# A change to a kernel

A Trainium2 kernel in raw Bass. Each change is traced through the code before it is run; then its result is given, and at the end why.

## The inputs

From the reference program:

~~~python
kernel_name = 'mk_seq_preln_d1_jaxref_r8_029e04'
~~~

The reference program's inputs, by name, type and shape:

~~~text
L0_attn_hidden_states: float32 [2, 2048, 128]
L0_attn_qkv_w: float32 [3072, 128]
L0_attn_z_w: float32 [1024, 128]
L0_attn_b_w: float32 [8, 128]
L0_attn_a_w: float32 [8, 128]
L0_attn_conv_w: float32 [3072, 1, 4]
L0_attn_dt_bias: float32 [8]
L0_attn_A_log: float32 [8]
L0_attn_norm_w: float32 [128]
L0_attn_out_w: float32 [128, 1024]
L0_ffn_W_router: float32 [128, 8]
L0_ffn_b_router: float32 [8]
L0_ffn_W1: float32 [8, 128, 512]
L0_ffn_b1: float32 [8, 512]
L0_ffn_W2: float32 [8, 512, 128]
L0_ffn_b2: float32 [8, 128]
~~~

## The kernel

This version passes the check below. Parts that the changes do not touch are left out, as marked.

~~~python
import concourse.bass as bass
from concourse import mybir
from contextlib import ExitStack
import numpy as np
def preln_delta_moe_kernel(nc, x_in, qkv_t, z_t, ab_t, conv_w, dt_bias, a_log, norm_w, out_t,
                           router_w, router_b, w1, b1, w2, b2, eye, parity_eye, low_tri, keep_in, out):
    F32, F16, I32 = mybir.dt.float32, mybir.dt.float16, mybir.dt.int32
    ALU, ACT, AX = mybir.AluOpType, mybir.ActivationFunctionType, mybir.AxisListType
    ds = bass.ds
    B, T, D = x_in.shape
    H = ab_t.shape[1] // 2
    C = 128
    NCH = B * T // C
    GC = 2
    GT = GC * C
    NG = NCH // GC
    NT = qkv_t.shape[1] // 128
    TAPS = conv_w.shape[2]
    PAD = TAPS - 1
    W = GT + PAD
    U = 2
    HU = H // U
    BLK = 32
# ... lines 24 to 28 left out
    WSCALE = 64.0
    RING = 4
    ctx = ExitStack()
    with ctx:
        ctx.enter_context(nc.allow_non_contiguous_dma("layout of blocks"))
        def sb(name, shape, dt=F32):
            return ctx.enter_context(nc.sbuf_tensor(name, shape, dt))
        def sem(name):
            return ctx.enter_context(nc.semaphore(name))
        xn_hi = sb("xn_hi", [128, B, PAD + T], F16)
        xn_lo = sb("xn_lo", [128, B, PAD + T], F16)
        wq_hi = sb("wq_hi", [128, NT * 128], F16)
        wq_lo = sb("wq_lo", [128, NT * 128], F16)
        wz_hi = sb("wz_hi", [128, H * 128], F16)
        wz_lo = sb("wz_lo", [128, H * 128], F16)
# ... lines 44 to 49 left out
        keep = sb("keep", [128, NG])
# ... lines 51 to 56 left out
        neg_acum = sb("neg_acum", [128, NCH, H])
        kq = sb("kq", [128, 2, 2, H, GT])
        kT = [kq[:, p, 0] for p in range(2)]
        qT = [kq[:, p, 1] for p in range(2)]
        xres = sb("xres", [128, GC, D])
        vT = sb("vT", [128, H, GT])
# ... lines 63 to 69 left out
        alpha_b, acum_b = part(0, 0), part(0, 1)
        Nm, AT = part(1, 0), part(1, 1)
        kd, V = part(2, 0), part(2, 1)
        R, zg = part(3, 0), part(3, 1)
        beta_d = sb("beta_d", [128, H, C])
        decay = sb("decay", [128, GC, H, C])
        kd_scale = sb("kd_scale", [128, GC, H])
        a_end = sb("a_end", [128, GC, H])
        blkN = sb("blkN", [128, BLK, BLK])
# ... lines 79 to 92 stand in the diff
        bst_t = sb("bst_t", [128, TW, 6])
        mv_t = sb("mv_t", [128, TW, 2])
        ssq4 = GTs[:, 6, :].rearrange("p (a b) -> p a b", a=4)
        mx = sb("mx", [128, 2, TW])
        cmp = beta_d[:, 0:4, :].rearrange("p a b -> p (a b)").rearrange("p (k a b c) -> p k a b c", k=2, a=TW, b=NE)
        wts = GTs[:, 7, 0:TW * NE].rearrange("p (a b) -> p a b", b=NE)
        rw = sb("rw", [128, NE])
# ... lines 100 to 110 left out
        zrow = AT[:, 0, 6, :]
        alpha_t = kd[:, 0, 0:2, :].rearrange("p a b -> p (a b)")
        tmp = [kd[:, 1, 2 * i:2 * i + 2, :].rearrange("p a b -> p (a b)") for i in range(4)]
        par_eye32 = AT[:, 1, 0:4, :].rearrange("p h c -> p (h c)").rearrange("p (a b) -> p a b", b=BLK)
        xn = V[:, 0, 0:TW, :]
        bst = bst_t[:, :, :]
        mv = mv_t[:, :, :]
        pj = [ctx.enter_context(nc.psum_tensor(f"pj{i}", [128, 512], F32)) for i in range(2)]
# ... lines 119 to 124 stand in the diff
        scr_acum = nc.dram_tensor("scr_acum", (B, 128, C), F32, kind="Internal").ap()
        scr_x2 = nc.dram_tensor("scr_x2", (128, NCH, D), F32, kind="Internal").ap()
        scr_n = nc.dram_tensor("scr_n", (GC * NB * H, BLK, BLK), F32, kind="Internal").ap()
        scr_t = nc.dram_tensor("scr_t", (GC * NB * H, BLK, BLK), F32, kind="Internal").ap()
        alpha_rows = scr_alpha.rearrange("b (c h) t -> (b c) (h t)", h=H)
        acum_rows = scr_acum.rearrange("b (c h) t -> (b c) (h t)", h=H)
        def sems(names):
# ... lines 132 to 136 left out
        proj_ready, raw_ready, prod_ready, sum_ready, conv_mid, conv_done = sems(
            "proj_ready raw_ready prod_ready sum_ready conv_mid conv_done")
        alpha_in, acum_in = sems("alpha_in0 alpha_in1"), sems("acum_in0 acum_in1")
        (diag_ready, decay_done, kk_ready, n_ready, ktr_ready, kd_ready, scale_ready, kq_ready, at_ready, aq_ready,
         vtr_ready, v_ready, z_mm, z_tanh, zg_ready) = sems(
            "diag_ready decay_done kk_ready n_ready ktr_ready kd_ready scale_ready kq_ready at_ready aq_ready "
            "vtr_ready v_ready z_mm z_tanh zg_ready")
        (n_out, blk_in, inv_step, inv_done, t_out, t_in, rdiag, y32_mm, y32_sb, r32_mm, r32_sb, y64_mm, y64_sb,
         r64_mm, R_ready) = sems(
# ... lines 146 to 165 left out
        RSQ = 2 + 3 * 3
        HALVES = GC * U
        order = [H + h for h in range(H)] + list(range(H)) + [2 * H + h for h in range(H)]
        INV = 2 * BLK
        RMS = 1 + RSQ
        def woven(*lists):
            return [x[i] for i in range(max(map(len, lists))) for x in lists if i < len(x)]
        def tiles(n0, n1, fill=()):
            out, fill, slots = [], list(fill), 2 * (n1 - n0)
            per = -(-len(fill) // slots) if fill else 0
            for n in range(n0, n1):
                for k, step in enumerate((("first", n + 1), ("last", n))):
                    if k == 0:
                        out.append(("conv", n))
                    out += [step] + fill[:per]
                    fill = fill[per:]
            return out
        def inv(s0, s1):
# ... lines 184 to 198 stand in the diff
        ATANH = [f32n(1.0 / (2 * k + 1)) for k in range(9)]
        def column(g, c):
            return g * GT + (g // (NG // B)) * PAD + PAD + C * c
        def xflat(t):
            return t[:, :, :].rearrange("p b t -> p (b t)")
        def xtile(t, i):
            return xflat(t)[:, ds(i * (TW * C) + (i // (T // (TW * C))) * PAD + PAD, TW * C)]
        def bc(ap, shape):
            return ap.to_broadcast(shape)
# ... lines 208 to 223 left out
        def _(sp):
            for dst, src in ((ident, eye), (par_eye32, parity_eye), (tri, low_tri), (keep, keep_in),
# ... lines 226 to 229 left out
                sp.dma_start(dst[tuple(slice(None) for _ in dst.shape)], src).then_inc(s_const, 16)
# ... lines 231 to 285 left out
            def x2_store(g, c):
                sp.wait_ge(s_scr, 32)
                sp.wait_ge(x2_ready, g * GC + c + 2)
                sp.dma_start(scr_x2[:, ds(g * GC + c, 1), :].rearrange("p a d -> p (a d)"), xres[:, c, :]).then_inc(x2_out, 16)
# ... lines 290 to 313 left out
            sp.dma_start(rb[:, :], bc(router_b.rearrange("(o e) -> o e", o=1), [128, NE])).then_inc(f_small, 16)
# ... lines 315 to 317 left out
            with sp.Fori(0, NCH // TW) as i:
                sp.wait_ge(f_y, i * NE + NE + 1)
                sp.dma_start(yt[:, ds(i * TW, TW), :], x_sb[:, ds(i * TW, TW), :]).then_inc(f_out, 16)
            sp.wait_ge(f_out, 16 * (NCH // TW))
        @block.gpsimd
        def _(pool):
            nc.gpsimd.memset(T64[:, :, :, :], 0.0)
            nc.gpsimd.memset(R, 0.0)
            nc.gpsimd.memset(S[:, :, :, :], 0.0)
            nc.gpsimd.memset(xn_hi[:, :, 0:PAD], 0.0)
            nc.gpsimd.memset(xn_lo[:, :, 0:PAD], 0.0).then_inc(s_zero, 1)
# ... lines 329 to 335 stand in the diff
                        beta_d[:, :, :], bc(ident[:, :].rearrange("p (o c) -> p o c", o=1), [128, H, C]),
                        bc(beta[:, ds(a * GC + c, 1), :].rearrange("p o (h u) -> p (o h) u", u=1), [128, H, C]),
                        ALU.mult).then_inc(diag_ready, 1)
                def add(n):
                    pool.wait_ge(prod_ready, a * NT + n + 1)
                    nc.gpsimd.tensor_tensor(tapA[:, n % RING, :], tapA[:, n % RING, :], tapB[:, n % RING, :],
                                            ALU.add).then_inc(sum_ready, 1)
                for step, *arg in STEPS:
                    if step == "begin":
                        diag(0)
                        add(0)
                    elif step == "conv" and arg[0] + 1 < NT:
# ... lines 348 to 367 stand in the diff
            for dst, src in ((wq_hi[:, 0:2048], kflat), (wq_hi[:, 2048:3072], qflat[:, 0:1024]),
                             (wz_hi[:, :], qflat[:, 1024:2048]), (wab_hi[:, :], vflat[:, 0:16])):
                nc.scalar.activation(dst, src, ACT.Copy, scale=WSCALE).then_inc(s_whi, 1)
            act.wait_ge(s_const, 128)
            nc.scalar.activation(nexp_a[:, :], alog[:, :], ACT.Exp).then_inc(s_nexp, 1)
            with act.Fori(0, NCH // TW) as i:
                act.wait_ge(s_xt, i + 1)
                nc.scalar.activation(xtile(xn_hi, i), pj[0][:, :], ACT.Copy).then_inc(s_xhi, 1)
                act.wait_ge(s_ab, i + 1)
                nc.scalar.activation(ab[:, ds(i * TW, TW), :].rearrange("p a b -> p (a b)"), kx[0][:, 0:TW * 2 * H],
                                     ACT.Copy, scale=1.0 / WSCALE).then_inc(s_abc, 1)
            act.wait_ge(s_abc, NCH // TW)
            nc.scalar.activation(beta[:, :, :], ab[:, :, 0:H], ACT.Exp, scale=-1.0).then_inc(s_gate_e, 1)
            act.wait_ge(s_gate_u, 1)
            nc.scalar.activation(tmp[1], tmp[1], ACT.Exp, scale=-1.0).then_inc(s_gate_e, 1)
            act.wait_ge(s_g, 1)
            nc.scalar.activation(alpha_t, tmp[0], ACT.Exp, scale=-1.0).then_inc(s_alpha, 1)
            act.wait_ge(s_arow, 1)
            nc.scalar.activation(rows, pj[0][:, 0:256].rearrange("p (a b) -> p a b", a=2), ACT.Copy).then_inc(s_arow_sb, 1)
            act.wait_ge(s_ccol, 1)
            nc.scalar.activation(neg_acum[:, :, :].rearrange("p a b -> p (a b)"), pj[1][:, 0:256], ACT.Copy,
                                 scale=-1.0).then_inc(s_ncum, 1)
            act.sem_inc(gt_ready, HALVES)
            act.sem_inc(sq_done, U)
            def prepare(step, arg, a):
                def evacuate(n):
                    act.wait_ge(proj_ready, a * NT + n + 1)
                    act.wait_ge(conv_done, a * NT + n + 1)
                    nc.scalar.activation(raw[:, n % RING, 0:W], pj[n % 2][:, 0:W], ACT.Copy,
                                         scale=1.0 / WSCALE).then_inc(raw_ready, 1)
                def products(n):
                    t = order[n]
                    act.wait_ge(raw_ready, a * NT + n + 1)
                    nc.scalar.activation(tapB[:, n % RING, :], raw[:, n % RING, 2:2 + GT], ACT.Copy,
                                         scale=taps[:, t, 2:3])
                    nc.scalar.activation(tapA[:, n % RING, :], raw[:, n % RING, 3:3 + GT], ACT.Copy,
                                         scale=taps[:, t, 3:4]).then_inc(prod_ready, 1)
                if step == "begin":
                    evacuate(0)
                    evacuate(1)
                    products(0)
                elif step == "conv":
                    n, = arg
                    if n + 2 < NT:
                        evacuate(n + 2)
# ... lines 413 to 451 stand in the diff
                        act.wait_ge(u_mm, g * HALVES + U * c + u + 1)
                        nc.scalar.activation(Us[:, HU * u:HU * u + HU, :], heads(rc[u]), ACT.Copy).then_inc(u_ready, 1)
                elif step == "o":
                    c, = arg
                    for u in range(U):
                        act.wait_ge(o_mm, g * HALVES + U * c + u + 1)
                        act.wait_ge(sq_done, g * HALVES + U * c + u + U)
                        for h in range(HU):
# ... lines 460 to 462 left out
                elif step == "g":
                    c, = arg
                    for u in range(U):
                        act.wait_ge(gtr_mm, g * HALVES + U * c + u + 1)
                        nc.scalar.activation(GTs[:, HU * u:HU * u + HU, :], heads(kx[u]), ACT.Copy).then_inc(gt_ready, 1)
            def stages(g, a):
                for step, *arg in STEPS:
                    if g is not None:
                        finish(step, arg, g)
                    if a is not None:
                        prepare(step, arg, a)
# ... lines 474 to 479 left out
            for e in range(NE):
                act.wait_ge(f_w1raw, 16 * NE)
                nc.scalar.activation(w1_hi[:, e, :], w1raw[:, e, :], ACT.Copy, scale=WSCALE).then_inc(f_whi, 1)
            act.wait_ge(f_small, 64)
            with act.Fori(0, NCH // TW) as i:
                act.wait_ge(f_xt, i + 1)
                nc.scalar.activation(x2T[:, :], kx[0][:, :], ACT.Copy)
                nc.scalar.activation(x2_hi[:, :], kx[0][:, :], ACT.Copy).then_inc(f_xhi, 1)
                act.wait_ge(f_sub, i + 1)
                nc.scalar.activation(rt[2], rt[1], ACT.Exp).then_inc(f_exp, 1)
                for e in range(NE):
                    for f in range(NF):
# ... lines 492 to 494 left out
                        nc.scalar.activation(hbuf[:, e % 2, f, :], pj[f % 2][:, :], ACT.Relu, bias=b1_sb[:, e, f:f + 1],
                                             scale=1.0 / WSCALE).then_inc(f_relu, 1)
# ... lines 497 to 500 left out
        def _(dve):
# ... lines 502 to 536 left out
            with dve.Fori(0, NCH // TW) as i:
# ... lines 538 to 541 left out
                nc.vector.tensor_tensor(xtile(xn_lo, i), pj[0][:, :], xtile(xn_hi, i), ALU.subtract).then_inc(s_xlo, 1)
# ... lines 543 to 565 left out
            nc.vector.tensor_tensor(v3(tmp[0]), v3(tmp[0]),
                                    bc(nexp_a[:, :].rearrange("p (o h) -> p o h", o=1), [128, NCH, H]),
                                    ALU.mult).then_inc(s_g, 1)
# ... lines 569 to 574 left out
            nc.vector.tensor_tensor_scan(crow[:, 1, :], rows[:, 1, :], zrow, 1.0, ALU.mult, ALU.add).then_inc(s_crow, 1)
# ... lines 576 to 578 left out
            dve.sem_inc(decay_done, GC)
            dve.sem_inc(scale_ready, GC)
            dve.sem_inc(conv_done, RING)
            dve.sem_inc(zg_ready, HALVES)
            dve.sem_inc(inv_done, 1)
            dve.sem_inc(x2_ready, 1)
            dve.sem_inc(S_ready, U)
# ... lines 586 to 592 stand in the diff
                    n, = arg
                    dve.wait_ge(sum_ready, a * NT + n + 1)
                    nc.vector.scalar_tensor_tensor(out=tapB[:, n % RING, :], in0=raw[:, n % RING, 1:1 + GT],
                                                   scalar=taps[:, order[n], 1:2], in1=tapA[:, n % RING, :],
                                                   op0=ALU.mult, op1=ALU.add).then_inc(conv_mid, 1)
                elif step == "last":
                    n, = arg
                    dst = (kT[par], qT[par], vT)[n // H]
                    dve.wait_ge(conv_mid, a * NT + n + 1)
                    nc.vector.scalar_tensor_tensor(out=dst[:, n % H, :], in0=raw[:, n % RING, 0:GT],
                                                   scalar=taps[:, order[n], 0:1], in1=tapB[:, n % RING, :],
                                                   op0=ALU.mult, op1=ALU.add).then_inc(conv_done, 1)
                elif step == "scan":
# ... lines 606 to 608 left out
                    nc.vector.tensor_tensor_scan(decay[:, c, :, :].rearrange("p h c -> p (h c)"),
                                                 alpha_b[:, c, :, :].rearrange("p h c -> p (h c)"),
                                                 beta_d[:, :, :].rearrange("p h c -> p (h c)"),
                                                 0.0, ALU.mult, ALU.add).then_inc(decay_done, 1)
                elif step == "kk":
                    c, = arg
                    for u in range(U):
                        dve.wait_ge(kk_ready, a * HALVES + U * c + u + 1)
                        dve.wait_ge(decay_done, a * GC + c + 1 + GC)
                        nc.vector.tensor_tensor(half(Nm, c, u), heads(kx[u]), half(decay, c, u),
                                                ALU.mult).then_inc(n_ready, 1)
                elif step == "inv":
                    s, = arg
                    if s:
                        dve.wait_ge(inv_step, a * (INV - 1) + s)
# ... lines 624 to 628 left out
                    else:
                        j = BLK - 1 - s // 2
                        r0, wd = (j + 1) // 2, BLK - j
                        nr = BLK // 2 - r0
                        if s % 2 == 0:
                            ins = nc.vector.tensor_tensor(prod[:, 0:nr, 0:wd], blkT[:, r0:, j:],
                                                          bc(blkN[:, j:j + 1, j:], [128, nr, wd]), ALU.mult)
                        else:
                            ins = nc.vector.tensor_reduce(blkT[:, r0:, j:j + 1], prod[:, 0:nr, 0:wd], AX.X, ALU.add,
# ... lines 638 to 670 stand in the diff
                    for c in range(GC):
                        for b in range(NB):
                            r = slice(BLK * b, BLK * b + BLK)
                            ins = nc.vector.transpose(R[r, c, :, r], T64[r, c, :, r] if b < 2 else T32[r, c, :, :])
                        ins.then_inc(rdiag, 1)
                elif step == "ks":
                    c, = arg
                    for u in range(U):
                        dve.wait_ge(ks_mm, g * HALVES + U * c + u + 1)
                        dve.wait_ge(v_ready, g * HALVES + U * c + u + 1)
# ... lines 681 to 686 left out
                elif step == "sd":
                    c, = arg
                    for u in range(U):
                        dve.wait_ge(sd_mm, g * HALVES + U * c + u + 1)
# ... lines 691 to 696 left out
                        ins.then_inc(S_ready, 1)
                elif step == "rms":
                    c, s = arg
                    if s == 0:
                        dve.wait_ge(sq_done, g * HALVES + U * c + 2 + U)
                        ins = nc.vector.tensor_scalar(rs[:, 0, 0:H], ssq[:, :], 1.0 / C, 1e-6, ALU.mult, ALU.add)
                    else:
                        dve.wait_ge(rms_step, (g * GC + c) * RMS + s)
                        ins = rsqrt_step(s - 1, rs[:, 0, 0:H], rs[:, 1, 0:H], rs[:, 2, 0:H])
                    ins.then_inc(rms_step, 1)
                elif step == "g":
                    c, = arg
                    dve.wait_ge(rms_step, (g * GC + c) * RMS + RMS)
                    for u in range(U):
# ... lines 711 to 715 left out
                        ins.then_inc(g_ready, 1)
                elif step == "out":
                    c, = arg
                    dve.wait_ge(xres_in[c], g * 16 + 16)
                    dve.wait_ge(out_mm, g * GC + c + 1)
                    nc.vector.tensor_tensor(xres[:, c, :], ob[0][:, 0:D], xres[:, c, :], ALU.add).then_inc(x2_ready, 1)
            def stages(g, a, par):
                for step, *arg in STEPS:
# ... lines 724 to 730 stand in the diff
                stages(2 * i + 1, 2 * i + 2, 0)
            stages(NG - 2, NG - 1, 1)
            stages(NG - 1, None, 0)
            for e in range(NE):
                dve.wait_ge(f_whi, e + 1)
                nc.vector.scalar_tensor_tensor(out=w1_lo[:, e, :], in0=w1raw[:, e, :], scalar=WSCALE,
                                               in1=w1_hi[:, e, :], op0=ALU.mult, op1=ALU.subtract).then_inc(f_wlo, 1)
# ... lines 738 to 741 left out
            with dve.Fori(0, NCH // TW) as i:
# ... lines 743 to 746 left out
                nc.vector.tensor_tensor(x2_lo[:, :], kx[0][:, :], x2_hi[:, :], ALU.subtract).then_inc(f_xlo, 1)
# ... lines 748 to 753 left out
                nc.vector.tensor_tensor(df, lg, bc(col(mx[:, 0, :]), [128, TW, NE]), ALU.subtract).then_inc(f_sub, 1)
# ... lines 755 to 768 left out
                nc.vector.tensor_tensor(wts[:, :, :], wt, bc(col(mx[:, 1, :]), [128, TW, NE]), ALU.mult).then_inc(f_acc, 1)
# ... lines 770 to 774 left out
                for e in range(NE):
# ... lines 776 to 781 left out
                    py = rc[e % 2][:, :].rearrange("p (a b) -> p a b", b=D)
# ... lines 783 to 789 left out
        def _(pe):
            mm, tr = nc.tensor.matmul, nc.tensor.transpose
            def carry(o):
                mm(o, wab_hi[:, :], wab_hi[:, :], start=True, stop=True)
            pe.wait_ge(s_const, 128)
            pe.wait_ge(s_wsplit, 1)
            with pe.Fori(0, NCH // TW) as i:
# ... lines 797 to 801 left out
                for j in range(TW):
                    hi = xtile(xn_hi, i)[:, C * j:C * j + C]
                    lo = xtile(xn_lo, i)[:, C * j:C * j + C]
# ... lines 805 to 814 left out
            for b in range(B):
                ins = tr(pj[1][:, C * b:C * b + C], crow[:, b, :], ident[:, :])
            ins.then_inc(s_ccol, 1)
            pe.wait_ge(s_zero, 1)
            pe.wait_ge(s_ncum, 1)
            def wait_kx(step, c, u, g, a):
                k = KX_USES.index((step, c)) - 1
                while True:
# ... lines 823 to 829 stand in the diff
                                   + U * c0 + u + 1 + (HALVES if kind == "g" else 0))
                        return
                    k -= 1
            def prepare(step, arg, g, a, par):
                def project(n):
                    t = order[n]
                    if n >= 2:
                        pe.wait_ge(raw_ready, a * NT + n - 1)
                    else:
                        pe.wait_ge(zg_ready, a * HALVES + U * (GC - 1) + n + 1)
                    w = slice(128 * t, 128 * t + 128)
                    cols = ds(column(a, 0) - PAD, W)
# ... lines 842 to 844 left out
                    mm(o, wq_hi[:, w], xflat(xn_lo)[:, cols], start=False, stop=True).then_inc(proj_ready, 1)
                def by_head(c, u, lhs, rhs_, done, need):
                    pe.wait_ge(conv_done, a * NT + need + RING)
                    wait_kx(step, c, u, g, a)
                    for h in range(HU):
                        hh = HU * u + h
                        o = heads(kx[u])[:, h, :]
                        cs = slice(C * c, C * c + C)
                        if rhs_ is None:
                            ins = tr(o, lhs[:, hh, cs], ident[:, :])
                        else:
                            ins = mm(o, lhs[:, hh, cs], rhs_[:, hh, cs], start=True, stop=True)
                    ins.then_inc(done, 1)
                if step == "begin":
                    for n in range(3):
                        project(n)
                elif step == "conv" and arg[0] + 3 < NT:
                    project(arg[0] + 3)
                elif step == "kk":
# ... lines 864 to 935 stand in the diff
                        pe.wait_ge(S_ready, g * HALVES + U * c + u + 1)
                        for h in range(HU):
                            hh = HU * u + h
                            ins = mm(heads(rc[u])[:, h, :], kT[1 - par][:, hh, C * c:C * c + C], S[:, c, hh, :],
                                     start=True, stop=True)
                        ins.then_inc(ks_mm, 1)
                elif step == "u":
                    c, = arg
                    pe.wait_ge(R_ready, g * GC + c + 1)
                    for u in range(U):
                        pe.wait_ge(rhs_ready, g * HALVES + U * c + u + 1)
# ... lines 947 to 950 left out
                elif step == "sd":
                    c, = arg
                    for u in range(U):
                        pe.wait_ge(u_ready, g * HALVES + U * c + u + 1)
                        pe.wait_ge(kd_ready, g * HALVES + U * c + u + 1)
# ... lines 956 to 959 left out
                elif step == "o":
                    c, = arg
                    pe.wait_ge(aq_ready, g * GC + c + 1 + GC)
                    pe.wait_ge(R_ready, g * GC + GC)
                    pe.wait_ge(x2_ready, g * GC + c + 1)
                    for u in range(U):
                        pe.wait_ge(u_ready, g * HALVES + U * c + u + 1)
                        pe.wait_ge(at_ready, g * HALVES + U * c + u + 1)
                        pe.wait_ge(g_ready, g * HALVES + U * c + u + 1)
# ... lines 969 to 974 left out
                elif step == "g":
                    c, = arg
                    for u in range(U):
                        pe.wait_ge(g_ready, g * HALVES + U * c + u + 1 + U)
# ... lines 979 to 988 left out
            def stages(g, a, par):
                for step, *arg in STEPS:
                    if g is not None:
                        finish(step, arg, g, a, par)
                    if a is not None:
                        prepare(step, arg, g, a, par)
# ... lines 995 to 1044 left out
def kernel(**inputs):
# ... lines 1046 to 1049 left out
    NGROUPS, PER = 16, 8
    blk = 32
    par = np.zeros((2, 64, blk // 2, blk), np.float32)
# ... lines 1053 to 1055 left out
    keep = np.ones((128, NGROUPS), np.float32)
# ... lines 1057 to 1081 left out
    for name, v in laid:
        v = np.ascontiguousarray(v)
        arrays[f"in_{name}"] = v
        args.append(nc.dram_tensor(f"in_{name}", v.shape, mybir.dt.from_np(v.dtype), kind="ExternalInput").ap())
    shape = a["attn_hidden_states"].shape
    args.append(nc.dram_tensor("out_0", shape, mybir.dt.float32, kind="ExternalOutput").ap())
# ... lines 1088 to 1090 left out
~~~

## The check

Each version is built for the chip and then run in the instruction-level simulator with its race detector on. The run must end, and the outputs must be finite and agree with the reference within bounds. A version can fail by a data race, a semaphore race, a deadlock, NaN or inf, wrong values, a read of memory that it has not written, or a refusal by the build. The simulator fills memory that was never written with NaN and refuses most reads of bytes that still belong to an earlier tile.

## Change 1, to the kernel above

~~~diff
--- before.py
+++ after.py
@@ -79,14 +79,16 @@
         blkT = sb("blkT", [128, BLK // 2, BLK])
         T64 = sb("T64", [128, GC, H, 2 * BLK])
         T32 = T64[:, :, :, 0:BLK]
-        Y32 = sb("Y32", [128, H, BLK])
-        Y64 = sb("Y64", [128, H, 2 * BLK])
-        prod = Y64[:, :, :].rearrange("p a b -> p (a b)").rearrange("p (a b) -> p a b", b=BLK)
+        Y32 = [sb("Y32", [128, H, BLK])[:, :, :]]
+        Y64 = [sb("Y64", [128, H, 2 * BLK])[:, :, :]]
+        prod = Y64[0].rearrange("p a b -> p (a b)").rearrange("p (a b) -> p a b", b=BLK)
         S = sb("S", [128, 2, H, 128])
         rhs = sb("rhs", [128, H, C])
         Us = sb("Us", [128, H, C])
         G = sb("G", [128, H, C])
         GTs = sb("GTs", [128, H, C])
+        Y32.append(GTs[:, 4:6, :].rearrange("p a b -> p (a b)").rearrange("p (h c) -> p h c", h=H))
+        Y64.append(GTs[:, 0:4, :].rearrange("p a b -> p (a b)").rearrange("p (h c) -> p h c", h=H))
         ssq = sb("ssq", [128, H])
         nac = sb("nac", [128, GC, H])
         rs = sb("rs", [128, 4, H])
@@ -119,6 +121,7 @@
         kx = [ctx.enter_context(nc.psum_tensor(f"kx{i}", [128, 512], F32)) for i in range(2)]
         rc = [ctx.enter_context(nc.psum_tensor(f"rc{i}", [128, 512], F32)) for i in range(2)]
         ob = [ctx.enter_context(nc.psum_tensor(f"ob{i}", [128, 512], F32)) for i in range(2)]
+        merge_banks = [ob, kx]
         def heads(bank):
             return bank[:, :].rearrange("p (h c) -> p h c", h=HU)
         scr_alpha = nc.dram_tensor("scr_alpha", (B, 128, C), F32, kind="Internal").ap()
@@ -184,15 +187,16 @@
             return [("inv", s) for s in range(s0, s1)]
         def rms(c):
             return [("rms", c, s) for s in range(RMS)]
-        STEPS = ([("begin",)] + tiles(0, 4) + [("rdiag",), ("ks", 0), ("merge", 0, 0)] + tiles(4, 5) + [("merge", 0, 1)]
-                 + tiles(5, 6) + [("scan", 0), ("merge", 0, 2)] + tiles(6, 7) + [("merge", 0, 3)] + tiles(7, 8)
-                 + [("scan", 1), ("kk", 0), ("merge", 1, 0), ("u", 0)] + tiles(8, 9) + [("merge", 1, 1), ("sd", 0)]
-                 + tiles(9, 10) + [("merge", 1, 2)] + tiles(10, 11) + [("merge", 1, 3)] + [("kk", 1), ("ks", 1), ("o", 0)]
-                 + tiles(11, 13) + [("u", 1)] + tiles(13, 14, inv(0, 2) + rms(0)) + [("g", 0), ("sd", 1)]
-                 + tiles(14, 16, inv(2, 14)) + [("out", 0), ("o", 1)] + tiles(16, 19, inv(14, 32))
-                 + woven(rms(1), inv(32, 32 + RMS)) + [("g", 1)]
-                 + tiles(19, 24, inv(32 + RMS, INV)) + [("out", 1), ("scale",), ("ktr",), ("kq",), ("vtr",), ("z",)])
-        KX_USES = [(s, c) for s, *arg in STEPS if s in ("kk", "g", "ktr", "kq", "vtr") for c in (arg or range(GC))]
+        STEPS = ([("begin",)] + tiles(0, 2) + [("ks", 0)] + tiles(2, 3) + [("rdiag",), ("merge", 0)] + tiles(3, 4)
+                 + [("scan", 0)] + tiles(4, 5) + [("merge", 1)] + tiles(5, 7) + [("merge", 2)] + tiles(7, 8)
+                 + [("scan", 1), ("merge", 3)] + tiles(8, 9) + [("kk", 0), ("u", 0), ("kk", 1)] + tiles(9, 10)
+                 + [("sd", 0)] + tiles(10, 11) + [("scale", 0), ("ks", 1), ("o", 0)] + tiles(11, 12)
+                 + [("ktr", 0), ("u", 1)] + tiles(12, 14) + [("sd", 1)] + tiles(14, 15, inv(0, 2) + rms(0))
+                 + [("g", 0), ("scale", 1)] + tiles(15, 17, inv(2, 14)) + [("out", 0), ("o", 1), ("ktr", 1)]
+                 + tiles(17, 18, inv(14, 22)) + woven(rms(1), inv(22, 22 + RMS)) + [("g", 1)]
+                 + tiles(18, 20, inv(22 + RMS, 52)) + [("out", 1)] + tiles(20, 22, inv(52, INV))
+                 + [("z", 0), ("kq", 0)] + tiles(22, 23) + [("z", 1)] + tiles(23, 24) + [("kq", 1), ("vtr", 0), ("vtr", 1)])
+        KX_USES = [(s, c) for s, *arg in STEPS if s in ("kk", "g", "ktr", "kq", "vtr") for c in arg]
         KX_TAKEN = {"kk": n_ready, "ktr": kd_ready, "kq": at_ready, "vtr": v_ready, "g": gt_ready}
         RMS_STEPS = 1 + RSQ
         f32n = lambda v: float(np.float32(v))
@@ -329,7 +333,7 @@
             pool.sem_inc(aq_ready, GC)
             pool.wait_ge(s_const, 128)
             pool.wait_ge(s_g, 1)
-            def stages(a):
+            def stages(a, par):
                 def diag(c):
                     pool.wait_ge(decay_done, a * GC + c + GC)
                     nc.gpsimd.tensor_tensor(
@@ -348,20 +352,17 @@
                         add(arg[0] + 1)
                     elif step == "scan" and arg[0] == 0:
                         diag(1)
-            def scale_q(a, par):
-                for c in range(GC):
-                    pool.wait_ge(acum_in[c], a * 16 + 16)
-                    pool.wait_ge(kq_ready, a * HALVES + U * c + 2)
-                    qc = qT[par][:, :, C * c:C * c + C]
-                    nc.gpsimd.tensor_tensor(qc, qc, acum_b[:, c, :, :], ALU.mult).then_inc(aq_ready, 1)
-            stages(0)
-            scale_q(0, 0)
+                    elif step == "kq":
+                        c, = arg
+                        pool.wait_ge(acum_in[c], a * 16 + 16)
+                        pool.wait_ge(kq_ready, a * HALVES + U * c + 2)
+                        qc = qT[par][:, :, C * c:C * c + C]
+                        nc.gpsimd.tensor_tensor(qc, qc, acum_b[:, c, :, :], ALU.mult).then_inc(aq_ready, 1)
+            stages(0, 0)
             with pool.Fori(0, (NG - 1) // 2) as i:
-                for p in range(2):
-                    stages(2 * i + 1 + p)
-                    scale_q(2 * i + 1 + p, 1 - p)
-            stages(NG - 1)
-            scale_q(NG - 1, (NG - 1) % 2)
+                stages(2 * i + 1, 1)
+                stages(2 * i + 2, 0)
+            stages(NG - 1, 1)
         @block.scalar
         def _(act):
             act.wait_ge(s_wraw, 80)
@@ -413,39 +414,41 @@
                     if n + 1 < NT:
                         products(n + 1)
                 elif step == "vtr":
-                    for c in range(GC):
-                        for u in range(U):
-                            act.wait_ge(vtr_ready, a * HALVES + U * c + u + 1)
-                            nc.scalar.activation(V[:, c, HU * u:HU * u + HU, :], heads(kx[u]), ACT.Copy).then_inc(v_ready, 1)
+                    c, = arg
+                    for u in range(U):
+                        act.wait_ge(vtr_ready, a * HALVES + U * c + u + 1)
+                        nc.scalar.activation(V[:, c, HU * u:HU * u + HU, :], heads(kx[u]), ACT.Copy).then_inc(v_ready, 1)
                 elif step == "z":
-                    for c in range(GC):
-                        for u in range(U):
-                            act.wait_ge(z_mm, a * HALVES + U * c + u + 1)
-                            nc.scalar.activation(zg[:, c, HU * u:HU * u + HU, :], heads(pj[u]), ACT.Tanh,
-                                                 scale=0.5 / WSCALE).then_inc(z_tanh, 1)
+                    c, = arg
+                    for u in range(U):
+                        act.wait_ge(z_mm, a * HALVES + U * c + u + 1)
+                        nc.scalar.activation(zg[:, c, HU * u:HU * u + HU, :], heads(pj[u]), ACT.Tanh,
+                                             scale=0.5 / WSCALE).then_inc(z_tanh, 1)
             def finish(step, arg, g):
                 if step == "merge":
-                    c, hop = arg
-                    k = g * GC + c
-                    if hop == 0:
-                        act.wait_ge(y32_mm, k + 1)
-                        py = ob[0][:, 0:H * BLK].rearrange("p (h c) -> p h c", h=H)
-                        nc.scalar.activation(Y32[96:128, :, :], py[96:128], ACT.Copy)
-                        nc.scalar.activation(Y32[32:64, :, :], py[32:64], ACT.Copy).then_inc(y32_sb, 1)
-                    elif hop == 1:
-                        act.wait_ge(r32_mm, k + 1)
-                        pr = ob[1][:, 0:H * BLK].rearrange("p (h c) -> p h c", h=H)
-                        nc.scalar.activation(T64[32:64, c, :, 0:32], pr[32:64], ACT.Copy, scale=-1.0)
-                        nc.scalar.activation(R[64:96, c, :, 96:128], pr[64:96], ACT.Copy, scale=-1.0)
-                        nc.scalar.activation(R[0:32, c, :, 32:64], pr[0:32], ACT.Copy, scale=-1.0).then_inc(r32_sb, 1)
-                    elif hop == 2:
-                        act.wait_ge(y64_mm, k + 1)
-                        nc.scalar.activation(Y64[64:128, :, :], ob[0][64:128, :].rearrange("p (h c) -> p h c", h=H),
-                                             ACT.Copy).then_inc(y64_sb, 1)
-                    else:
-                        act.wait_ge(r64_mm, k + 1)
-                        nc.scalar.activation(R[0:64, c, :, 64:128], ob[1][0:64, :].rearrange("p (h c) -> p h c", h=H),
-                                             ACT.Copy, scale=-1.0).then_inc(R_ready, 1)
+                    hop, = arg
+                    for c in range(GC):
+                        k = g * GC + c
+                        y_bank, r_bank = merge_banks[c]
+                        if hop == 0:
+                            act.wait_ge(y32_mm, k + 1)
+                            py = y_bank[:, 0:H * BLK].rearrange("p (h c) -> p h c", h=H)
+                            nc.scalar.activation(Y32[c][96:128], py[96:128], ACT.Copy)
+                            nc.scalar.activation(Y32[c][32:64], py[32:64], ACT.Copy).then_inc(y32_sb, 1)
+                        elif hop == 1:
+                            act.wait_ge(r32_mm, k + 1)
+                            pr = r_bank[:, 0:H * BLK].rearrange("p (h c) -> p h c", h=H)
+                            nc.scalar.activation(T64[32:64, c, :, 0:32], pr[32:64], ACT.Copy, scale=-1.0)
+                            nc.scalar.activation(R[64:96, c, :, 96:128], pr[64:96], ACT.Copy, scale=-1.0)
+                            nc.scalar.activation(R[0:32, c, :, 32:64], pr[0:32], ACT.Copy, scale=-1.0).then_inc(r32_sb, 1)
+                        elif hop == 2:
+                            act.wait_ge(y64_mm, k + 1)
+                            nc.scalar.activation(Y64[c][64:128], y_bank[64:128, :].rearrange("p (h c) -> p h c", h=H),
+                                                 ACT.Copy).then_inc(y64_sb, 1)
+                        else:
+                            act.wait_ge(r64_mm, k + 1)
+                            nc.scalar.activation(R[0:64, c, :, 64:128], r_bank[0:64, :].rearrange("p (h c) -> p h c", h=H),
+                                                 ACT.Copy, scale=-1.0).then_inc(R_ready, 1)
                 elif step == "u":
                     c, = arg
                     for u in range(U):
@@ -586,7 +589,7 @@
             dve.sem_inc(g_ready, U)
             def half(t, c, u):
                 return t[:, c, HU * u:HU * u + HU, :]
-            def prepare(step, arg, a, par):
+            def prepare(step, arg, g, a, par):
                 if step == "begin":
                     step, arg = "first", [0]
                 if step == "first" and arg[0] < NT:
@@ -638,33 +641,35 @@
                                                           negate=True)
                     ins.then_inc(inv_step if s < INV - 1 else inv_done, 1)
                 elif step == "scale":
-                    for c in range(GC):
-                        dve.wait_ge(acum_in[c], a * 16 + 16)
-                        end = keep[:, ds(a, 1)] if c == GC - 1 else 1.0
-                        nc.vector.tensor_scalar(kd_scale[:, c, :], decay[:, c, :, C - 1], end, None, ALU.mult)
-                        nc.vector.tensor_scalar(a_end[:, c, :], acum_b[:, c, :, C - 1], end, None, ALU.mult)
-                        nc.vector.tensor_copy(nac[:, c, :], neg_acum[:, ds(a * GC + c, 1), :].rearrange("p a h -> p (a h)")
-                                              ).then_inc(scale_ready, 1)
+                    c, = arg
+                    if g is not None:
+                        dve.wait_ge(S_ready, g * HALVES + U * c + 2 + U)
+                    dve.wait_ge(acum_in[c], a * 16 + 16)
+                    end = keep[:, ds(a, 1)] if c == GC - 1 else 1.0
+                    nc.vector.tensor_scalar(kd_scale[:, c, :], decay[:, c, :, C - 1], end, None, ALU.mult)
+                    nc.vector.tensor_scalar(a_end[:, c, :], acum_b[:, c, :, C - 1], end, None, ALU.mult)
+                    nc.vector.tensor_copy(nac[:, c, :], neg_acum[:, ds(a * GC + c, 1), :].rearrange("p a h -> p (a h)")
+                                          ).then_inc(scale_ready, 1)
                 elif step == "ktr":
-                    for c in range(GC):
-                        for u in range(U):
-                            dve.wait_ge(ktr_ready, a * HALVES + U * c + u + 1)
-                            dve.wait_ge(scale_ready, a * GC + c + 1 + GC)
-                            sc = kd_scale[:, c, HU * u:HU * u + HU].rearrange("p (h o) -> p h o", o=1)
-                            nc.vector.tensor_tensor(half(kd, c, u), heads(kx[u]), bc(sc, [128, HU, C]),
-                                                    ALU.mult).then_inc(kd_ready, 1)
+                    c, = arg
+                    for u in range(U):
+                        dve.wait_ge(ktr_ready, a * HALVES + U * c + u + 1)
+                        dve.wait_ge(scale_ready, a * GC + c + 1 + GC)
+                        sc = kd_scale[:, c, HU * u:HU * u + HU].rearrange("p (h o) -> p h o", o=1)
+                        nc.vector.tensor_tensor(half(kd, c, u), heads(kx[u]), bc(sc, [128, HU, C]),
+                                                ALU.mult).then_inc(kd_ready, 1)
                 elif step == "kq":
-                    for c in range(GC):
-                        for u in range(U):
-                            dve.wait_ge(kq_ready, a * HALVES + U * c + u + 1)
-                            nc.vector.tensor_tensor(half(AT, c, u), heads(kx[u]), half(decay, c, u),
-                                                    ALU.mult).then_inc(at_ready, 1)
+                    c, = arg
+                    for u in range(U):
+                        dve.wait_ge(kq_ready, a * HALVES + U * c + u + 1)
+                        nc.vector.tensor_tensor(half(AT, c, u), heads(kx[u]), half(decay, c, u),
+                                                ALU.mult).then_inc(at_ready, 1)
                 elif step == "z":
-                    for c in range(GC):
-                        for u in range(U):
-                            dve.wait_ge(z_tanh, a * HALVES + U * c + u + 1)
-                            nc.vector.scalar_tensor_tensor(out=half(zg, c, u), in0=half(zg, c, u), scalar=1.0,
-                                                           in1=heads(pj[u]), op0=ALU.add, op1=ALU.mult).then_inc(zg_ready, 1)
+                    c, = arg
+                    for u in range(U):
+                        dve.wait_ge(z_tanh, a * HALVES + U * c + u + 1)
+                        nc.vector.scalar_tensor_tensor(out=half(zg, c, u), in0=half(zg, c, u), scalar=1.0,
+                                                       in1=heads(pj[u]), op0=ALU.add, op1=ALU.mult).then_inc(zg_ready, 1)
             def finish(step, arg, g):
                 if step == "rdiag":
                     dve.wait_ge(t_in, g * (16 * GC * NB) + 16 * GC * NB)
@@ -724,7 +729,7 @@
                     if g is not None:
                         finish(step, arg, g)
                     if a is not None:
-                        prepare(step, arg, a, par)
+                        prepare(step, arg, g, a, par)
             stages(None, 0, 0)
             with dve.Fori(0, (NG - 1) // 2) as i:
                 stages(2 * i, 2 * i + 1, 1)
@@ -823,7 +828,7 @@
                     kind, c0 = KX_USES[k]
                     if k < 0:
                         if g is not None:
-                            pe.wait_ge(v_ready, g * HALVES + U * c0 + u + 1)
+                            pe.wait_ge(R_ready, g * GC + GC)
                         return
                     if (g if kind == "g" else a) is not None:
                         pe.wait_ge(KX_TAKEN[kind], (g if kind == "g" else a) * HALVES
@@ -864,72 +869,72 @@
                     for u in range(U):
                         by_head(arg[0], u, kT[par], kT[par], kk_ready, H)
                 elif step == "ktr":
-                    for c in range(GC):
-                        for u in range(U):
-                            by_head(c, u, kT[par], None, ktr_ready, H)
+                    for u in range(U):
+                        by_head(arg[0], u, kT[par], None, ktr_ready, H)
                 elif step == "kq":
-                    for c in range(GC):
-                        for u in range(U):
-                            by_head(c, u, kT[par], qT[par], kq_ready, 2 * H)
+                    for u in range(U):
+                        by_head(arg[0], u, kT[par], qT[par], kq_ready, 2 * H)
                 elif step == "vtr":
-                    for c in range(GC):
-                        for u in range(U):
-                            by_head(c, u, vT, None, vtr_ready, 3 * H)
+                    for u in range(U):
+                        by_head(arg[0], u, vT, None, vtr_ready, 3 * H)
                 elif step == "z":
-                    for c in range(GC):
-                        for u in range(U):
-                            if c == 0:
-                                pe.wait_ge(raw_ready, a * NT + NT - 1 + u)
-                            else:
-                                pe.wait_ge(zg_ready, a * HALVES + U * (c - 1) + u + 1 + HALVES)
-                            cols = ds(column(a, c), C)
-                            hi, lo = xflat(xn_hi)[:, cols], xflat(xn_lo)[:, cols]
-                            w = slice(512 * u, 512 * u + 512)
-                            mm(pj[u][:, :], hi, wz_hi[:, w], start=True, stop=False)
-                            mm(pj[u][:, :], hi, wz_lo[:, w], start=False, stop=False)
-                            mm(pj[u][:, :], lo, wz_hi[:, w], start=False, stop=True).then_inc(z_mm, 1)
+                    c, = arg
+                    for u in range(U):
+                        if c == 0:
+                            pe.wait_ge(raw_ready, a * NT + NT - 1 + u)
+                        else:
+                            pe.wait_ge(zg_ready, a * HALVES + U * (c - 1) + u + 1 + HALVES)
+                        cols = ds(column(a, c), C)
+                        hi, lo = xflat(xn_hi)[:, cols], xflat(xn_lo)[:, cols]
+                        w = slice(512 * u, 512 * u + 512)
+                        mm(pj[u][:, :], hi, wz_hi[:, w], start=True, stop=False)
+                        mm(pj[u][:, :], hi, wz_lo[:, w], start=False, stop=False)
+                        mm(pj[u][:, :], lo, wz_hi[:, w], start=False, stop=True).then_inc(z_mm, 1)
             def merge(g, c, hop):
                 k = g * GC + c
+                y_bank, r_bank = merge_banks[c]
                 if hop == 0:
                     pe.wait_ge(t_in, g * (16 * GC * NB) + 16 * GC * NB)
                     pe.wait_ge(rdiag, k + 1)
                     if c == 0:
                         pe.wait_ge(x2_ready, k + 1)
                     else:
-                        pe.wait_ge(R_ready, k)
-                    carry(ob[0][0:2 * H, 0:2 * H])
-                    py = ob[0][:, 0:H * BLK].rearrange("p (h c) -> p h c", h=H)
+                        pe.wait_ge(v_ready, g * HALVES + HALVES)
+                    carry(y_bank[0:2 * H, 0:2 * H])
+                    py = y_bank[:, 0:H * BLK].rearrange("p (h c) -> p h c", h=H)
                     for h in range(H):
                         mm(py[32:64, h], Nm[0:32, c, h, 32:64], T64[0:32, c, h, 0:32], start=True, stop=True)
                         ins = mm(py[96:128, h], Nm[64:96, c, h, 96:128], T32[64:96, c, h, :], start=True, stop=True)
                     ins.then_inc(y32_mm, 1)
                 elif hop == 1:
                     pe.wait_ge(y32_sb, k + 1)
-                    pe.wait_ge(g_ready, g * HALVES + U)
-                    carry(ob[1][96:96 + 2 * H, 0:2 * H])
-                    pr = ob[1][:, 0:H * BLK].rearrange("p (h c) -> p h c", h=H)
+                    if c == 0:
+                        pe.wait_ge(g_ready, g * HALVES + U)
+                    carry(r_bank[96:96 + 2 * H, 0:2 * H])
+                    pr = r_bank[:, 0:H * BLK].rearrange("p (h c) -> p h c", h=H)
                     for h in range(H):
-                        mm(pr[0:32, h], Y32[32:64, h, :], R[32:64, c, h, 32:64], start=True, stop=True)
-                        mm(pr[32:64, h], R[32:64, c, h, 32:64], Y32[32:64, h, :], start=True, stop=True)
-                        ins = mm(pr[64:96, h], Y32[96:128, h, :], R[96:128, c, h, 96:128], start=True, stop=True)
+                        mm(pr[0:32, h], Y32[c][32:64, h, :], R[32:64, c, h, 32:64], start=True, stop=True)
+                        mm(pr[32:64, h], R[32:64, c, h, 32:64], Y32[c][32:64, h, :], start=True, stop=True)
+                        ins = mm(pr[64:96, h], Y32[c][96:128, h, :], R[96:128, c, h, 96:128], start=True, stop=True)
                     ins.then_inc(r32_mm, 1)
                 elif hop == 2:
                     pe.wait_ge(r32_sb, k + 1)
-                    carry(ob[0][0:2 * H, 0:2 * H])
-                    py = ob[0][64:128, :].rearrange("p (h c) -> p h c", h=H)
+                    carry(y_bank[0:2 * H, 0:2 * H])
+                    py = y_bank[64:128, :].rearrange("p (h c) -> p h c", h=H)
                     for h in range(H):
                         ins = mm(py[:, h], Nm[0:64, c, h, 64:128], T64[0:64, c, h, :], start=True, stop=True)
                     ins.then_inc(y64_mm, 1)
                 else:
                     pe.wait_ge(y64_sb, k + 1)
-                    carry(ob[1][96:96 + 2 * H, 0:2 * H])
-                    pr = ob[1][0:64, :].rearrange("p (h c) -> p h c", h=H)
+                    carry(r_bank[96:96 + 2 * H, 0:2 * H])
+                    pr = r_bank[0:64, :].rearrange("p (h c) -> p h c", h=H)
                     for h in range(H):
-                        ins = mm(pr[:, h], Y64[64:128, h, :], R[64:128, c, h, 64:128], start=True, stop=True)
+                        ins = mm(pr[:, h], Y64[c][64:128, h, :], R[64:128, c, h, 64:128], start=True, stop=True)
                     ins.then_inc(r64_mm, 1)
             def finish(step, arg, g, a, par):
                 if step == "merge":
-                    merge(g, *arg)
+                    for c in range(GC):
+                        merge(g, c, *arg)
                 elif step == "ks":
                     c, = arg
                     for u in range(U):
~~~

### Trace

1. Hunks in order.
   - Buffers: Y32 and Y64 become two-element lists. Copy 1 lies in GTs rows 4:6 and 0:4, and `prod` views Y64[0].
   - `merge_banks = [ob, kx]`.
   - STEPS is reordered. `merge` takes only a hop; scale, ktr, kq, vtr and z take a chunk; KX_USES follows.
   - Pool: the q scaling moves into a `kq` step, with `par` passed in.
   - ACT: vtr and z per chunk; merge loops over both chunks with their own banks.
   - DVE: scale, ktr, kq and z per chunk; scale gains a wait on S_ready.
   - PE: the first kx wait becomes R_ready; ktr, kq, vtr and z are per chunk; merge gets new banks and a v_ready wait.

2. Shapes. H = 8, from the 1024-column wz slices and `512 * u`. GTs[:,4:6,:] gives 256 = 8·32 elements and GTs[:,0:4,:] gives 512 = 8·64, so both rearranges are exact. GTs is allocated before the appends. `prod` from Y64[0] is [128,16,32]. `Y32[c][96:128]` slices an AP just as `py[96:128]` does. No new SBUF allocation is made.

3. Step lists. Tiles cover 0–2, 2–3, 3–4, 4–5, 5–7, 7–8, 8–9, 9–10, 10–11, 11–12, 12–14, 14–15, 15–17, 17–18, 18–20, 20–22, 22–23, 23–24, which is all 24. RSQ = 11 and RMS = 12. The fills are 14 over 2 slots (7 each), 12 over 4 (3), 8 over 2 (4), 18 over 4 (5), 12 over 4 (3). No fill is dropped. inv runs 0–2, 2–14, 14–22, 22–34 woven, 34–52, 52–64, in order.

4. Can ACT write Y32[1] or Y64[1] while the last group's `out` matmuls still read GTs? PE runs `pe.wait_ge(x2_ready, k + 1)` for chunk 0 of hop 0. With the initial 1, g = 3 needs 7, so six earlier outs have been consumed. ACT waits for y32_mm, which follows. In the other direction, `g` writes GTs only after gtr_mm, and PE issues that transpose after its hop 3 reads. The Trainium skill's TensorE page says matmuls start and complete in program order, so both directions are ordered.

5. kx as merge banks. The last earlier use is vtr chunk 1. v_ready carries no initial credit in the printed increments; hop 0, chunk 1 waits `g * HALVES + HALVES`. For g = 0 that is 4, meaning both chunks and both halves are copied out. Hop 1 writes kx[1] later on the same queue, so it is covered. Hop 2 rewrites kx[0] after r32_sb, which follows the Y32 copies. Hop 3 rewrites kx[1] after y64_sb, and hop 2 already waited for r32_sb.

6. Does the removed v_ready wait before kk 0 leave a gap? KX_USES is kk0, kk1, ktr0, g0, ktr1, g1, kq0, kq1, vtr0, vtr1. For kk0, k = -1 and PE waits `R_ready >= g*GC + GC`. That is chunk 1's last kx[1] read; kx[0]'s last read preceded it through y64_sb. The vtr reads are covered by step 5. With g None nothing merged. With a None, g0 walks back past ktr0, kk1 and kk0 to the same R_ready wait.

7. Other kx links. g0 waits kd_ready a·4+u+1 (ktr0). ktr1 waits gt_ready g·4+u+1+4, or in the first group walks back to ktr0. kq0 waits g1's copies, g·4+2+u+1+4. vtr0 waits kq1's at_ready. DVE and ACT reach these consumers in the same step order, so no cycle appears.

8. merge semaphores. k = 2g, 2g+1 are produced and consumed in chunk order by PE and ACT. rdiag is raised once per chunk. The g_ready wait now stands only on chunk 0, whose r_bank is ob[1]. Chunk 1 uses kx[1], so ob's wait is not needed there. `o` still waits for R_ready g·GC+GC before using ob.

9. Early scale(a). Is a_end[:,0] still needed by sd 0 of g? scale 0 waits S_ready g·4+4, where the initial 2 leaves g·4+2, so both halves of sd 0 are done. scale 1 needs g·4+6, so sd 1 is done. kd_scale reads decay after kk0 and kk1 both waited on decay_done. nac's reader is in left-out lines. If it is ks, then ks c precedes sd c through rhs_ready, u_mm and sd_mm.

10. Early ktr(a) overwrites kd. ktr0's transposes follow sd 0's matmuls in PE's queue, and DVE writes only after ktr_ready. ktr1 likewise follows sd 1. Nm: kk0 follows hop 3 on PE, so the merge reads are finished.

11. ks 0 before rdiag. rc's last use is sd 1 of the earlier group; `pe.wait_ge(S_ready, g*HALVES + U*c + u + 1)` closes it. The order ks, u, sd on rc, rhs and Us is unchanged, and o0 still precedes u1.

12. z moves ahead of tiles 22 and 23. The last project is 23, at conv 20. evacuate(23) is in ACT's conv 21, before z0. PE's z0 waits raw_ready a·24+23 and a·24+24, so pj is free. evacuate(23) needs conv_done a·24+24, which with four credits is tile 19. z1 waits for z0's zg_ready; DVE reaches z0 before tile 22. The next `begin` waits a·4+3 and a·4+4, which with four initial credits are the earlier group's z1 halves. zg's reader g1 is ordered through g_ready on PE.

13. Pool kq inside the step loop. Chunk 0 is scaled after kq_ready a·4+2, chunk 1 after a·4+4, and the write stays in its own columns. add(23) comes at conv 22, after kq0. kq0 on PE waits only for conv_done of sixteen tiles and gt_ready, so Pool is not blocked by add(23). Parities 0, 1, 0, …, 1 match DVE's.

14. `prod` aliases Y64[0]. inv begins at tile 14 on DVE, after it waited on sd_mm of g. PE's hop 3 reads of Y64[0] came earlier on PE. The accesses are ordered.

15. SP's load order is in left-out lines. scale 0 now needs acum_in(a) before inv, out 0 and out 1. Were that load queued behind those, DVE would hang; no printed line shows so.

16. The riskiest new access is the chunk 1 merge in kx and GTs. It is closed by the v_ready wait in hop 0, the x2_ready wait, and `pe.wait_ge(R_ready, g * GC + GC)`. The remaining doubt is a deadlock through SP's unseen order. The forecast is a pass.

Verdict before the run: it passes the check (chance of passing: 77 in 100).

### Result

The version passed the check.

## Why change 1 passed

A near version failed with a data race:

~~~text
RaceCondition: Single-core race (core 0)
WRITE(a_end) without proper synchronization with prior op READ(a_end) which is DVE instruction #419, but this WRITE is only synchronized with DVE instructions through #417.
Prior Instruction I-2809 : DVE TensorScalarPtr wait:S[sd_mm]>=R[DVE_tmp_2689] out=[dt.float32@S_set+1024:[[2048, 128], [1, 128]]] in=[dt.float32@S_set:[[2048, 128], [1, 128]], dt.float32@a_end_set:[[16, 128], [1, 1]], dt.float32@rc0_set:[[512, 128], [1, 128]]] op0=AluOpType.mult reverse0=False op1=AluOpType.add reverse1=False apply_transpose=False is_tensor_scalar_addr=False is_scalar_tensor_tensor=True is_tensor_tensor_scan=False negate_second_output=False 
[cut]
~~~

From that version to this one:

~~~diff
--- before.py
+++ after.py
@@ -590,5 +590,5 @@
             def half(t, c, u):
                 return t[:, c, HU * u:HU * u + HU, :]
-            def prepare(step, arg, a, par):
+            def prepare(step, arg, g, a, par):
                 if step == "begin":
                     step, arg = "first", [0]
@@ -643,4 +643,6 @@
                 elif step == "scale":
                     c, = arg
+                    if g is not None:
+                        dve.wait_ge(S_ready, g * HALVES + U * c + 2 + U)
                     dve.wait_ge(acum_in[c], a * 16 + 16)
                     end = keep[:, ds(a, 1)] if c == GC - 1 else 1.0
@@ -728,5 +730,5 @@
                         finish(step, arg, g)
                     if a is not None:
-                        prepare(step, arg, a, par)
+                        prepare(step, arg, g, a, par)
             stages(None, 0, 0)
             with dve.Fori(0, (NG - 1) // 2) as i:
~~~

The easiest place to break is `a_end`. The new STEPS put `("scale", 0)` for the coming group one tile after `("sd", 0)` of the running group, on the same engine. The near version lacked only the `S_ready` wait and the `g` argument that carries its group.

Its message names the pair's read: instruction I-2809, waiting on `sd_mm`, reads `a_end_set` at offset 0 and `S_set` at offset 0, and writes `S_set+1024`. `S` holds 2·8·128 = 2048 elements a partition, so this is sd 0. The writing instruction is cut from the message; the only write of `a_end` in the printed code is `nc.vector.tensor_scalar(a_end[:, c, :], ...)`, here in scale 0, and the repair puts its wait in front of it. The message says that write was ordered only through #417, before read #419.

The rule comes from the message: the checker wants proper synchronization, here a semaphore wait, even between two Vector instructions that touch the same bytes. The Trainium skill's VectorE page reports stale same-engine reads after writes; it gives no measurement for a write after a read.

This version adds `dve.wait_ge(S_ready, g * HALVES + U * c + 2 + U)`. After the initial 2, value g·4+4 means both halves of sd 0 are finished, and g·4+6 those of sd 1. The simulator pass settles nothing about the chip.

The trace in hindsight. The forecast was right. Step 9 decided it, with the right counts for `S_ready`. Step 13 has one false statement: "kq0 on PE waits only for conv_done of sixteen tiles and gt_ready". In the first group `g` is None, so `wait_kx` skips g 1 and waits for ktr 1's `kd_ready` instead; Pool is still not blocked, since none of these waits needs add(23), which stands behind kq 0 in Pool's queue. Steps 9 (the reader of `nac`), 10 (that sd reads `kd`) and 11 (rc's last use) lean partly on left-out lines. Step 15 left the order of SP's loads open; the finished run settles that no hang follows from it in the simulator.

To carry over. When a reordered schedule moves a per-chunk overwrite close behind the step that reads the old values, check for a wait on that step's completion semaphore even when both run on the Vector engine, and recount its target with the initial credits.
